# A change to a kernel

A Trainium2 kernel in Tile for eight cores. Each change is traced through the code before it is run; then its result is given, and at the end why.

## The inputs

From the reference program:

~~~python
kernel_name = 'mk_adj_preln_d2_adj_r2_4a18cd'
_drawn_inputs = setup_float32
def setup_float32(seed: int=0):
    np.random.seed(seed)
    _w = jnp.asarray
    def _rec_inputs():
        import jax
        import jax.numpy as jnp
        _gk = jax.random.key(0)
        x = -0.0005207 + 1.001 * jax.random.normal(jax.random.fold_in(_gk, 1), (2048, 256), jnp.float32)
        _w = (1.0 + jnp.arange(2048, dtype=jnp.float32)) ** (-0.5)
        _w = _w / _w.mean()
        _pij = jnp.clip(0.0078125 * _w[:, None] * _w[None, :], 0.0, 1.0)
        _a = jax.random.uniform(jax.random.fold_in(_gk, 2), (2048, 2048)) < _pij
        _af = _a.astype(jnp.float32)
        adj = _af
        return (x, adj)
    x, adj = _rec_inputs()
    def _L0_gnn_setup():
        import jax, jax.numpy as jnp
        import numpy as np
        N = 2048
        INPUT_DIM = 256
        KEY_DIM = 64
        OUT_DIM = 256
        N_HEADS = 8
        IDENTITY_BIAS = 0.01
        MASK_VAL = 1e+16
        def _xavier(key, shape, gain=np.sqrt(2.0)):
            std = gain * np.sqrt(2.0 / (shape[-2] + shape[-1]))
            return jax.random.normal(key, shape, dtype=jnp.float32) * np.float32(std)
        key = jax.random.key(0)
        kx, ka, kk, kq, kv, ko = jax.random.split(key, 6)
        node_matrix = jax.random.normal(kx, (N, INPUT_DIM), dtype=jnp.float32)
        adjacency_matrix = jax.random.bernoulli(ka, 0.01, (N, N)).astype(jnp.float32)
        Wks = _xavier(kk, (N_HEADS, INPUT_DIM, KEY_DIM))
        Wqs = _xavier(kq, (N_HEADS, INPUT_DIM, KEY_DIM))
        Wvs = _xavier(kv, (N_HEADS, INPUT_DIM, KEY_DIM))
        Wo = _xavier(ko, (N_HEADS, KEY_DIM, OUT_DIM))
        return {'node_matrix': node_matrix, 'adjacency_matrix': adjacency_matrix, 'Wks': Wks, 'Wqs': Wqs, 'Wvs': Wvs, 'Wo': Wo}
    _L0_gnn_all = _L0_gnn_setup()
    _L0_gnn_in = {k: v for k, v in _L0_gnn_all.items() if k in ('Wks', 'Wqs', 'Wvs', 'Wo')}
    del _L0_gnn_all
    def _L1_gnn_setup():
        import jax, jax.numpy as jnp
        import numpy as np
        EPS = 1e-08
        key = jax.random.key(0)
        k1, k2, k3, k4 = jax.random.split(key, 4)
        N, IN, OUT = (4096, 256, 256)
        x = jax.random.normal(k1, (N, IN), dtype=jnp.float32)
        adj = jax.random.uniform(k2, (N, N), dtype=jnp.float32)
        W = jax.random.normal(k3, (OUT, IN), dtype=jnp.float32) * (1.0 / np.sqrt(IN))
        b = jax.random.normal(k4, (OUT,), dtype=jnp.float32) * 0.01
        return {'x': x, 'adj': adj, 'W': W, 'b': b}
    _L1_gnn_all = _L1_gnn_setup()
    _L1_gnn_in = {k: v for k, v in _L1_gnn_all.items() if k in ('W', 'b')}
    del _L1_gnn_all
    return {'x': x, 'adj': adj, 'L0_gnn_Wks': _L0_gnn_in['Wks'], 'L0_gnn_Wqs': _L0_gnn_in['Wqs'], 'L0_gnn_Wvs': _L0_gnn_in['Wvs'], 'L0_gnn_Wo': _L0_gnn_in['Wo'], 'L1_gnn_W': _L1_gnn_in['W'], 'L1_gnn_b': _L1_gnn_in['b']}
def setup_float32(seed=0):
    import zlib
    import numpy as np
    out = dict(_drawn_inputs(seed))
    spreads = {}
    factors = {'L1_gnn_b': 8.0}
    for name, (base, spread) in spreads.items():
        noise = np.random.default_rng([zlib.crc32(name.encode()), seed]).standard_normal(out[name].shape)
        drawn = base * np.exp(spread * noise) if base else spread * noise
        out[name] = jnp.asarray(drawn.astype(out[name].dtype))
    for name, factor in factors.items():
        out[name] = (out[name] * factor).astype(out[name].dtype)
    return out
def setup_inputs():
    return {k: jnp.asarray(v).astype(jnp.bfloat16) for k, v in setup_float32(0).items()}
~~~

## The kernel

This version passes the check below.

~~~python
import math
import concourse.bass as bass
from concourse import mybir
BF = mybir.dt.bfloat16
F32 = mybir.dt.float32
ACT = mybir.ActivationFunctionType
ALU = mybir.AluOpType
GROUPS = [list(range(8))]
N, D, H, KD = 2048, 256, 8, 64
ROWS = 256
NP = 4
VW = KD + 1
POOL_MASKS = (5, 7, 10, 12, 15, 17, 20, 22, 24, 27)
VC = 2 * 2 * VW
def input_shard_spec():
    rows = ("core_a", "core_b", "hbm")
    return {"x": (rows, None), "adj": (rows, None)}
def kernel(tc, ins, outs):
    nc = tc.nc
    out = outs[0]
    x_d, adj_d = ins["x"], ins["adj"]
    wk_d, wq_d, wv_d, wo_d = (ins["L0_gnn_" + k] for k in ("Wks", "Wqs", "Wvs", "Wo"))
    w_d, b_d = ins["L1_gnn_W"], ins["L1_gnn_b"]
    pid = nc.vector.partition_id()
    nc.scalar.preload_act_table_set("natural_log_exp_and_others")
    with (
        tc.sbuf_pool(name="const", bufs=1) as cp,
        tc.sbuf_pool(name="work", bufs=3) as wp,
        tc.psum_pool(name="psum", bufs=1) as pp,
    ):
        kr = [cp.tile([128, 8, ROWS], BF, name=f"kr{i}") for i in range(NP)]
        vr = [cp.tile([128, 8, VC], BF, name=f"vr{i}") for i in range(NP)]
        hr = [cp.tile([128, 8, D + 2], BF, name=f"hr{i}") for i in range(2)]
        recs = cp.tile([128, 2, NP, 2], F32, name="recs")
        ones = cp.tile([128, 1], BF, name="ones")
        half = cp.tile([128, 1], F32, name="half")
        orr = [cp.tile([128, 8, D], BF, name=f"orr{i}") for i in range(2)]
        shared = [*kr, *vr, *hr, *orr]
        x_sb = cp.tile([128, 2, 2, D], BF, name="x_sb")
        wl = {nm: cp.tile([128, H, 2 * KD], BF, name="w" + nm) for nm in "kqv"}
        lnd = cp.tile([128, 4], F32, name="lnd")
        wl2 = {nm: cp.tile([128, 2, 2 * KD], BF, name="w2" + nm) for nm in "kq"}
        wr = {nm: [cp.tile([128, 2, n], BF, name=f"r{nm}{n}") for n in (128, 384)] for nm in "kq"}
        adj_sb = [cp.tile([128, N], BF, name=f"adj{t}") for t in range(2)]
        wo_sb = cp.tile([128, NP, 2, D], BF, name="wo_sb")
        wo_mean = cp.tile([128, NP, 1], F32, name="wo_mean")
        ssq = cp.tile([128, 1], F32, name="ssq")
        w_sb = cp.tile([128, 2, D], BF, name="w_sb")
        b_sb = cp.tile([128, D], BF, name="b_sb")
        ident = cp.tile([128, 128], BF, name="ident")
        eyeb = cp.tile([128, 128], BF, name="eyeb")
        eps = cp.tile([128, 2], F32, name="eps")
        ks = [cp.tile([128, ROWS], BF, name=f"ks{i}") for i in range(NP)]
        vs = cp.tile([128, NP, 2, 2, VW], BF, name="vs")
        qz = [cp.tile([128, 2, 2, 128], BF, name=f"qz{c}") for c in range(NP)]
        hn = cp.tile([128, 2, D], BF, name="hn")
        hT = [cp.tile([128, 2, 128], BF, name=f"hT{t}") for t in range(2)]
        AT = [cp.tile([128, 16, 128], BF, name=f"AT{t}") for t in range(2)]
        raw = cp.tile([128, 2, 128], BF, name="raw")
        delta = cp.tile([128, 2, 128], BF, name="delta")
        minus = cp.tile([128, 1], BF, name="minus")
        deg = cp.tile([128, 2], F32, name="deg")
        dis = cp.tile([128, 2], F32, name="dis")
        wT = cp.tile([128, 2, D], BF, name="wT")
        xb = cp.tile([128, 2, D], F32, name="xb")
        def load_w(nm, src, eng, h0, h1):
            dst = wl2[nm] if h1 == 2 else wl[nm]
            eng.dma_start(out=dst[:, 0:h1 - h0, :], in_=src[h0:h1, :, :].rearrange("h (p i) k -> p h (i k)", i=2))
        def reorder_w(nm, part, eng):
            src, n = ((wl2[nm], 2), (wl[nm], 6))[part]
            eng.tensor_copy(out=wr[nm][part][:].rearrange("p i (h k) -> p h i k", h=n),
                            in_=src[:, 0:n, :].rearrange("p h (i k) -> p h i k", i=2))
        def load_adj(t):
            nc.sync.dma_start(out=adj_sb[t][:], in_=adj_d[t * 128:(t + 1) * 128, :])
        def hold(t):
            nc.gpsimd.memset(t, 0.0)
        def layernorm_stats(src, name):
            st = wp.tile([128, 6], F32, name="st" + name)
            nc.vector.bn_stats(st[:], src)
            mv = wp.tile([128, 2], F32, name="mv" + name)
            nc.vector.bn_aggr(mv[:], st[:])
            return mv
        def rsqrt(dst, src, eps_ap):
            ln = wp.tile(list(src.shape), F32, name="ln")
            nc.scalar.activation(ln[:], src, ACT.Ln, bias=eps_ap)
            nc.scalar.activation(dst, ln[:], ACT.Exp, scale=-0.5)
        def slow_rows(t, gather):
            bias = wp.tile([128, N], F32, name="slow_bias", bufs=1)
            adjm = wp.tile([128, N], BF, name="slow_adj", bufs=1)
            nc.vector.tensor_copy(out=adjm[:], in_=adj_sb[t][:])
            own = bass.ds(pid * ROWS + t * 128, 128)
            nc.vector.tensor_tensor(out=adjm[:, own], in0=adjm[:, own], in1=ident[:], op=ALU.max)
            nc.vector.tensor_scalar(out=bias[:], in0=adjm[:], scalar1=-1.0, scalar2=1e16, op0=ALU.add, op1=ALU.mult)
            eye = wp.tile([128, 128], F32, name="slow_eye", bufs=1)
            nc.vector.tensor_scalar_mul(out=eye[:], in0=ident[:], scalar1=0.01)
            nc.vector.tensor_tensor(out=bias[:, own], in0=bias[:, own], in1=eye[:], op=ALU.add)
            x1 = pp.tile([128, D], F32, name="slow_x1", tag="tr")
            nc.tensor.matmul(x1[:], ident[:], x_sb[:, t, 0, :], start=True, stop=False)
            for c in range(NP):
                att = wp.tile([128, 2, KD], BF, name="slow_att")
                for hh in range(2):
                    S = wp.tile([128, N], F32, name="slow_s", bufs=1)
                    for j in range(4):
                        ps = pp.tile([128, 512], F32, name="slow_sc", tag="sc", bufs=3)
                        nc.tensor.matmul(ps[:], qz[c][:, t, hh, :], kr[c][:, 2 * j:2 * j + 2, :].rearrange("p r q -> p (r q)"), start=True, stop=True)
                        cols = slice(512 * j, 512 * j + 512)
                        nc.vector.scalar_tensor_tensor(out=S[:, cols], in0=ps[:], scalar=KD ** -0.5, in1=bias[:, cols],
                                                       op0=ALU.mult, op1=ALU.add)
                    top = wp.tile([128, 1], F32, name="slow_top")
                    nc.vector.tensor_reduce(out=top[:], in_=S[:], axis=mybir.AxisListType.X, op=ALU.max)
                    neg = wp.tile([128, 1], F32, name="slow_neg")
                    nc.vector.tensor_scalar_mul(out=neg[:], in0=top[:], scalar1=-1.0)
                    p = wp.tile([128, N], BF, name="slow_p", bufs=1)
                    nc.scalar.activation(p[:], S[:], ACT.Exp, bias=neg[:])
                    pT = wp.tile([128, 16, 128], BF, name="slow_pt", bufs=1)
                    for g in range(2):
                        tp = pp.tile([128, 8, 128], BF, name="slow_tp", tag="sc", bufs=3)
                        for k in range(8):
                            nc.tensor.transpose(tp[:, k, :], p[:, (8 * g + k) * 128:(8 * g + k + 1) * 128], ident[:])
                        nc.vector.tensor_copy(out=pT[:, 8 * g:8 * g + 8, :], in_=tp[:])
                    a = pp.tile([128, VW], F32, name="slow_av", tag="av")
                    for kt in range(16):
                        o = ((kt % 2) * 2 + hh) * VW
                        nc.tensor.matmul(a[:], pT[:, kt, :], vr[c][:, kt // 2, o:o + VW], start=kt == 0, stop=kt == 15)
                    rec = wp.tile([128, 1], F32, name="slow_rec")
                    nc.vector.reciprocal(rec[:], a[:, KD:VW])
                    nc.vector.tensor_scalar_mul(out=att[:, hh, :], in0=a[:, 0:KD], scalar1=rec[:])
                tp = pp.tile([128, 128], BF, name="slow_atp", tag="sc", bufs=3)
                nc.tensor.transpose(tp[:], att[:].rearrange("p h k -> p (h k)"), ident[:])
                attT = wp.tile([128, 128], BF, name="slow_attT")
                nc.vector.tensor_copy(out=attT[:], in_=tp[:])
                nc.tensor.matmul(x1[:], attT[:], wo_sb[:, c, 0, :], start=False, stop=c == 3)
            mv = layernorm_stats(x1[:], "s")
            ln = wp.tile([128, 1], F32, name="slow_ln")
            nc.scalar.activation(ln[:], mv[:, 1:2], ACT.Ln, bias=eps[:, 0:1])
            sc = wp.tile([128, 1], F32, name="slow_rs")
            nc.scalar.activation(sc[:], ln[:], ACT.Exp, scale=-0.5, bias=lnd[:, 2 + t:3 + t])
            xm = wp.tile([128, D], F32, name="slow_xm")
            nc.vector.tensor_scalar(out=xm[:], in0=x1[:], scalar1=mv[:, 0:1], scalar2=0.0, op0=ALU.subtract, op1=ALU.max)
            h1 = wp.tile([128, D + 2], BF, name="slow_h1")
            nc.vector.memset(h1[:, D:D + 2], 0.0)
            nc.vector.tensor_scalar_mul(out=hn[:, t, :], in0=xm[:], scalar1=sc[:])
            tp = pp.tile([128, 2, 128], BF, name="slow_htp", tag="sc", bufs=3)
            for d in range(2):
                nc.tensor.transpose(tp[:, d, :], hn[:, t, d * 128:(d + 1) * 128], ident[:])
            nc.vector.tensor_copy(out=hT[t][:], in_=tp[:])
            hw = pp.tile([128, D], F32, name="slow_hw", tag="sc", bufs=3)
            for d in range(2):
                nc.tensor.matmul(hw[:], hT[t][:, d, :], wT[:, d, :], start=d == 0, stop=d == 1)
            nc.vector.tensor_copy(out=h1[:, 0:D], in_=hw[:])
            gather(hr[t], h1[:])
            nc.vector.tensor_tensor(out=xb[:, t, :], in0=x1[:], in1=b_sb[:], op=ALU.add)
        with (
            tc.collective(replica_groups=GROUPS, shared_outs=[t[:] for t in shared], sems=len(shared)) as cc,
            tc.manual_schedule(),
        ):
            sem = {id(t): s for t, s in zip(shared, cc.sems)}
            def gather(dst, src):
                inc = cc.remote_dma_broadcast_einops(dst[:], src, remote_sem=sem[id(dst)], repeat="R p f -> S p R f")
                cc.wait_inc(sem[id(dst)], inc, acquire=[dst[:]])
            def warm_up(n, src, tag):
                ps = pp.tile([128, 128], F32, name="warm", tag=tag, bufs=3 if tag == "sc" else 1)
                for _ in range(n):
                    nc.tensor.matmul(ps[:], src, src, start=True, stop=True)
            nc.sync.dma_start(out=x_sb[:, :, 0, :], in_=x_d[:, :].rearrange("(t p) d -> p t d", p=128))
            load_w("k", wk_d, nc.scalar, 0, 2)
            load_w("q", wq_d, nc.scalar, 0, 2)
            load_adj(0)
            load_w("k", wk_d, nc.sync, 2, 8)
            load_w("v", wv_d, nc.scalar, 0, 8)
            nc.gpsimd.memset(ones[:], 1.0)
            nc.gpsimd.memset(half[:], -0.5)
            nc.gpsimd.memset(minus[:], -1.0)
            nc.vector.memset(eps[:, 0:1], 1e-5)
            nc.vector.memset(eps[:, 1:2], 1e-8)
            nc.gpsimd.memset(ident[:], 0.0)
            nc.gpsimd.affine_select(out=ident[:], in_=ident[:], compare_op=ALU.not_equal, fill=1.0, base=0,
                                    pattern=[[-1, 128]], channel_multiplier=1)
            nc.vector.memset(qz[0][:], 0.0)
            nc.gpsimd.memset(vs[:], 1.0)
            for c in range(1, NP):
                nc.gpsimd.memset(qz[c][:], 0.0)
            nc.gpsimd.tensor_scalar(out=eyeb[:], in0=ident[:], scalar1=math.exp(0.01), scalar2=0.0, op0=ALU.mult, op1=ALU.add)
            mvs = [layernorm_stats(x_sb[:, t, 0, :], f"a{t}") for t in range(2)]
            rss = []
            for t in range(2):
                rs = wp.tile([128, 1], F32, name=f"rs{t}")
                rsqrt(rs[:], mvs[t][:, 1:2], eps[:, 0:1])
                rss.append(rs)
            for t in range(2):
                nc.vector.tensor_scalar(out=hn[:, t, :], in0=x_sb[:, t, 0, :], scalar1=mvs[t][:, 0:1], scalar2=rss[t][:],
                                        op0=ALU.subtract, op1=ALU.mult)
            reorder_w("k", 0, nc.vector)
            warm_up(30, qz[0][:, 0, 0, :], "sc")
            for t in range(2):
                hp = pp.tile([128, 2, 128], BF, name="hp", tag="sc", bufs=3)
                for i in range(2):
                    nc.tensor.transpose(hp[:, i, :], hn[:, t, i::2], ident[:])
                nc.vector.tensor_scalar_max(out=hT[t][:], in0=hp[:], scalar1=0.0)
            def project(nm, c):
                ps = pp.tile([128, ROWS], F32, name="pj" + nm, tag="av" if nm == "k" or c == 2 else "tr")
                for t in range(2):
                    for i in range(2):
                        nc.tensor.matmul(ps[:, t * 128:(t + 1) * 128], wr[nm][c > 0][:, i, max(c - 1, 0) * 128:max(c, 1) * 128],
                                         hT[t][:, i, :], start=i == 0, stop=i == 1)
                return ps
            def project_k(c, eng):
                ps = project("k", c)
                if eng is nc.scalar:
                    eng.copy(ks[c][:], ps[:])
                else:
                    eng.tensor_copy(out=ks[c][:], in_=ps[:])
            def project_q(c):
                ps = project("q", c)
                for hh in range(2):
                    r = slice(hh * 64, hh * 64 + 64)
                    nc.vector.tensor_copy(out=qz[c][r, :, hh, :], in_=ps[r, :].rearrange("p (t q) -> p t q", t=2))
            def transpose_adj(t, k0, n, eng, pieces=1):
                ps = pp.tile([128, n, 128], BF, name="tp", tag="tr" if t else "sc", bufs=1 if t else 3)
                for k in range(n):
                    nc.tensor.transpose(ps[:, k, :], adj_sb[t][:, (k0 + k) * 128:(k0 + k + 1) * 128], ident[:])
                m = n // pieces
                for j in range(pieces):
                    dst, src = AT[t][:, k0 + j * m:k0 + (j + 1) * m, :], ps[:, j * m:(j + 1) * m, :]
                    if eng is nc.scalar:
                        eng.copy(dst, src)
                    else:
                        eng.tensor_copy(out=dst, in_=src)
            def diagonal(t):
                return AT[t][:, bass.ds(pid * 2 + t, 1), :]
            def patch_adj(t):
                nc.vector.tensor_copy(out=raw[:, t:t + 1, :], in_=diagonal(t))
                nc.vector.tensor_tensor(out=diagonal(t), in0=raw[:, t:t + 1, :], in1=eyeb[:].unsqueeze(1), op=ALU.max)
            def patch_delta(t):
                nc.vector.tensor_tensor(out=delta[:, t:t + 1, :], in0=diagonal(t), in1=raw[:, t:t + 1, :], op=ALU.subtract)
            def project_v(t, tag):
                ps = pp.tile([128, H, KD], F32, name="vp", tag=tag, bufs=3 if tag == "sc" else 1)
                for i in range(2):
                    nc.tensor.matmul(ps[:], hT[t][:, i, :], wl["v"][:, :, i * KD:(i + 1) * KD],
                                     start=i == 0, stop=i == 1)
                return ps
            def store_v(ps, t, eng):
                dst, src = vs[:, :, t, :, 0:KD], ps[:].rearrange("p (c h) k -> p c h k", c=NP)
                if eng is nc.scalar:
                    eng.copy(dst, src)
                else:
                    eng.tensor_copy(out=dst, in_=src)
            def send_v(c):
                gather(vr[c], vs[:, c, :, :, :].rearrange("p t h w -> p (t h w)"))
            def send_k(c):
                gather(kr[c], ks[c][:])
            def count_degrees(t):
                ps = pp.tile([128, 1], F32, name="dg", tag="tr")
                for kt in range(16):
                    nc.tensor.matmul(ps[:], AT[t][:, kt, :], ones[:], start=kt == 0, stop=False)
                nc.tensor.matmul(ps[:], delta[:, t, :], minus[:], start=False, stop=True)
                return ps
            def store_degrees(t, ps):
                nc.vector.tensor_copy(out=deg[:, t:t + 1], in_=ps[:])
            reorder_w("q", 0, nc.vector)
            project_k(0, nc.scalar)
            send_k(0)
            hold(wl["q"][0:1, 0, 0:1])
            load_w("q", wq_d, nc.sync, 2, 8)
            transpose_adj(0, 0, 8, nc.scalar)
            reorder_w("k", 1, nc.vector)
            project_q(0)
            transpose_adj(0, 8, 8, nc.vector)
            project_k(1, nc.scalar)
            store_v(project_v(0, "tr"), 0, nc.scalar)
            vp1 = project_v(1, "sc")
            patch_adj(0)
            store_v(vp1, 1, nc.vector)
            send_k(1)
            send_v(0)
            hold(adj_sb[1][0:1, 0:1])
            load_adj(1)
            patch_delta(0)
            steps = [(t, c, g) for t in range(2) for c in range(NP) for g in range(4)]
            P, av, atT, wo = {}, {}, {}, {}
            def pieces(s):
                return [slice(0, 4)] if s < 31 else [slice(0, 2), slice(2, 4)]
            def scores(s):
                t, c, g = steps[s]
                ps = pp.tile([128, 4, 2, 128], F32, name="sc", tag="sc", bufs=3)
                for k in range(4):
                    kt = 4 * g + k
                    nc.tensor.matmul(ps[:, k, :, :], kr[c][:, kt // 2, (kt % 2) * 128:(kt % 2) * 128 + 128], qz[c][:, t, :, :],
                                     start=True, stop=True)
                p = wp.tile([128, 4, 2, 128], BF, name="p", bufs=12)
                for k in pieces(s):
                    nc.scalar.activation(p[:, k], ps[:, k], ACT.Exp, scale=KD ** -0.5)
                P[s] = p
            def mask(s):
                t, c, g = steps[s]
                p = P[s]
                m = AT[t][:, 4 * g:4 * g + 4, :].unsqueeze(2).broadcast_to([128, 4, 2, 128])
                for k in pieces(s):
                    eng = nc.gpsimd if s in POOL_MASKS else nc.vector
                    eng.tensor_tensor(out=p[:, k], in0=p[:, k], in1=m[:, k], op=ALU.mult)
            def values(s):
                t, c, g = steps[s]
                p = P.pop(s)
                if g == 0:
                    av[t, c] = pp.tile([128, 2, VW], F32, name="av", tag="tr" if (t, c) == (1, 3) else "av")
                a = av[t, c]
                for k in range(4):
                    kt = 4 * g + k
                    for hh in range(2):
                        o = ((kt % 2) * 2 + hh) * VW
                        nc.tensor.matmul(a[:, hh, :], p[:, k, hh, :], vr[c][:, kt // 2, o:o + VW],
                                         start=kt == 0 and hh == 0, stop=kt == 15, skip_group_check=True)
            def reciprocals(t, c):
                nc.vector.reciprocal(recs[:, t, c, :].unsqueeze(2), av[t, c][:, :, KD:VW])
            def scale_att(t, c, eng):
                a = av.pop((t, c))
                rec = recs[:, t, c, :]
                att = wp.tile([128, 2, KD], BF, name="att")
                if eng is nc.scalar:
                    for hh in range(2):
                        eng.activation(att[:, hh, :], a[:, hh, 0:KD], ACT.Copy, scale=rec[:, hh:hh + 1])
                else:
                    eng.tensor_tensor(out=att[:], in0=a[:, :, 0:KD], in1=rec.unsqueeze(2).broadcast_to([128, 2, KD]), op=ALU.mult)
                atT[t, c] = att
            def normalise(t, c):
                reciprocals(t, c)
                scale_att(t, c, nc.vector)
            def transpose_att(t, c, eng=nc.vector):
                last = t == 1 and c >= 2
                tp = pp.tile([128, 128], BF, name="atp", tag="sc" if last else "tr", bufs=3 if last else 1)
                nc.tensor.transpose(tp[:], atT[t, c][:].rearrange("p h k -> p (h k)"), ident[:])
                attT = wp.tile([128, 128], BF, name="attT", bufs=5)
                if eng is nc.scalar:
                    eng.copy(attT[:], tp[:])
                else:
                    eng.tensor_copy(out=attT[:], in_=tp[:])
                atT[t, c] = attT
            def project_out(t, cs, part=0):
                if t not in wo:
                    wo[t] = pp.tile([128, t + 1, D], F32, name="wo", tag="av" if t else "tr")
                if t == 1 and cs[0] == 0:
                    nc.tensor.matmul(wo[t][:, part, :], ident[:], x_sb[:, t, part, :], start=part == 1, stop=False, skip_group_check=True)
                for c in cs:
                    nc.tensor.matmul(wo[t][:, part, :], atT[t, c][:], wo_sb[:, c, part, :], start=t == 0 and c == 0, stop=c == 3,
                                     skip_group_check=True)
            xT, row = {}, {}
            def project_out_transposed(t, cs):
                if t not in xT:
                    xT[t] = pp.tile([128, 2, 128], F32, name="xT", tag="sc", bufs=3)
                    for d in range(2):
                        nc.tensor.matmul(xT[t][:, d, :], x_sb[:, t, 1, d * 128:(d + 1) * 128], ident[:], start=d == 0, stop=False,
                                         skip_group_check=True)
                for c in cs:
                    for d in range(2):
                        nc.tensor.matmul(xT[t][:, d, :], wo_sb[:, c, 1, d * 128:(d + 1) * 128], atT[t, c][:], start=False, stop=c == 3,
                                         skip_group_check=True)
            def relu_first():
                xm = wp.tile([128, D], BF, name="xm0")
                nc.gpsimd.tensor_scalar(out=xm[:], in0=wo[0][:], scalar1=row[0][:, 0:1], scalar2=0.0, op0=ALU.subtract, op1=ALU.max)
                xT[0] = xm
            def transpose_first():
                ps = pp.tile([128, 2, 128], BF, name="xtp", tag="sc", bufs=3)
                for d in range(2):
                    nc.tensor.transpose(ps[:, d, :], xT[0][:, d * 128:(d + 1) * 128], ident[:])
                xm = wp.tile([128, 2, 128], BF, name="xm")
                nc.scalar.copy(xm[:], ps[:])
                xT[0] = xm
            def relu_rows(t):
                xm = wp.tile([128, 2, 128], BF, name="xm")
                nc.vector.tensor_scalar_max(out=xm[:], in0=xT[t][:], scalar1=0.0)
                xT[t] = xm
            def project_rows(t):
                hw = pp.tile([128, D], F32, name="hw", tag="sc", bufs=3)
                for d in range(2):
                    nc.tensor.matmul(hw[:], xT[t][:, d, :], wT[:, d, :], start=d == 0, stop=d == 1)
                xT[t] = hw
            def keep_rows():
                x1 = cp.tile([128, D], F32, name="x1")
                nc.vector.tensor_tensor(out=x1[:], in0=wo[0][:, 0, :], in1=x_sb[:, 0, 0, :], op=ALU.add)
                wo[0] = x1
            def row_stats(t):
                row[t] = layernorm_stats(wo[t][:], "b")
            def row_scale(t):
                sc = wp.tile([128, 1], F32, name="sc1")
                if t == 0:
                    mv = row[0]
                    ve = wp.tile([128, 1], F32, name="ve")
                    nc.gpsimd.tensor_tensor(out=ve[:], in0=mv[:, 1:2], in1=eps[:, 0:1], op=ALU.add)
                    nc.gpsimd.tensor_tensor(out=ve[:], in0=ve[:], in1=half[:], op=ALU.pow)
                    nc.gpsimd.tensor_tensor(out=sc[:], in0=ve[:], in1=dis[:, 0:1], op=ALU.mult)
                else:
                    sq = wp.tile([128, D], F32, name="sq")
                    nc.scalar.activation(sq[:], wo[1][:, 1, :], ACT.Square, accum_out=ssq[:])
                    ln = wp.tile([128, 1], F32, name="lnv")
                    nc.scalar.activation(ln[:], ssq[:], ACT.Ln, bias=eps[:, 0:1], scale=1.0 / D)
                    nc.scalar.activation(sc[:], ln[:], ACT.Exp, scale=-0.5, bias=lnd[:, 2 + t:3 + t])
                row[t] = sc
            cnts = {}
            def row_counts(t):
                h1 = wp.tile([128, D + 2], BF, name="h1")
                nc.vector.memset(h1[:, D + 1:D + 2], 0.0)
                low = wp.tile([128, 8], F32, name="low")
                rec = recs[:, t, :, :].rearrange("p c h -> p (c h)")
                nc.vector.tensor_scalar(out=low[:], in0=rec, scalar1=1e20, scalar2=None, op0=ALU.is_lt)
                good = wp.tile([128, 8], F32, name="good")
                nc.vector.scalar_tensor_tensor(out=good[:], in0=rec, scalar=1e-30, in1=low[:], op0=ALU.is_gt, op1=ALU.mult,
                                               accum_out=h1[:, D:D + 1])
                cnts[t] = h1
            def row_send(t):
                sc, h1 = row[t], cnts[t]
                if t == 0:
                    nc.scalar.activation(h1[:, 0:D], xT[t][:], ACT.Copy, scale=sc[:])
                else:
                    nc.vector.tensor_scalar_mul(out=h1[:, 0:D], in0=xT[t][:], scalar1=sc[:])
                gather(hr[t], h1[:])
            def restore(t):
                nc.vector.tensor_copy(out=diagonal(t), in_=raw[:, t:t + 1, :])
            def add_bias():
                nc.gpsimd.tensor_tensor(out=xb[:, 0, :], in0=wo[0][:], in1=b_sb[:], op=ALU.add)
                nc.vector.tensor_tensor(out=xb[:, 1, :], in0=wo[1][:, 0, :], in1=b_sb[:], op=ALU.add)
            def degree_scale(t):
                nc.gpsimd.tensor_tensor(out=lnd[:, t:t + 1], in0=deg[:, t:t + 1], in1=eps[:, 1:2], op=ALU.add)
                nc.gpsimd.tensor_tensor(out=dis[:, t:t + 1], in0=lnd[:, t:t + 1], in1=half[:], op=ALU.pow)
            def log_scales():
                nc.scalar.activation(lnd[:, 2:4], dis[:], ACT.Ln)
            G = {}
            def spread(kh, it, Rs):
                if it not in G:
                    G[it] = pp.tile([128, D], F32, name="gps", tag="sc", bufs=3)
                for R in Rs:
                    nc.tensor.matmul(G[it][:], AT[it][:, 2 * R + kh, :], hr[kh][:, R, 0:D],
                                     start=kh == 0 and R == 0, stop=kh == 1 and R == 7)
            def transpose_w():
                ps = pp.tile([128, 2, D], BF, name="wtp", tag="tr")
                for o in range(2):
                    for d in range(2):
                        nc.tensor.transpose(ps[:, d, o * 128:(o + 1) * 128], w_sb[:, o, d * 128:(d + 1) * 128], ident[:])
                nc.vector.tensor_copy(out=wT[:], in_=ps[:])
            def centre_x():
                nc.vector.tensor_scalar(out=x_sb[:, 1, 1, :], in0=x_sb[:, 1, 0, :], scalar1=mvs[1][:, 0:1], scalar2=None,
                                        op0=ALU.subtract)
            def mean_wo(c):
                nc.vector.tensor_reduce(out=wo_mean[:, c, :], in_=wo_sb[:, c, 0, :], axis=mybir.AxisListType.X, op=ALU.add)
            def scale_mean():
                nc.vector.tensor_scalar(out=wo_mean[:], in0=wo_mean[:], scalar1=1.0 / D, scalar2=None, op0=ALU.mult)
            def centre_wo(cs):
                for c in cs:
                    nc.vector.tensor_scalar(out=wo_sb[:, c, 1, :], in0=wo_sb[:, c, 0, :], scalar1=wo_mean[:, c, :], scalar2=None,
                                            op0=ALU.subtract)
            extra = {}
            def at(s, *fns):
                extra.setdefault(s, []).extend(fns)
            def late_loads():
                hold(wo_sb[0:1, 0, 0, 0:1])
                nc.sync.dma_start(out=wo_sb[:, :, 0, :], in_=wo_d[:, :, :].rearrange("(c h2) k o -> (h2 k) c o", h2=2))
                hold(w_sb[0:1, 0, 0:1])
                nc.sync.dma_start(out=w_sb[:], in_=w_d[:, :].rearrange("(t p) d -> p t d", p=128))
                hold(b_sb[0:1, 0:1])
                nc.sync.dma_start(out=b_sb[:], in_=b_d[:].unsqueeze(0).broadcast_to([128, D]))
            at(0, lambda: project_k(2, nc.vector), lambda: send_k(2), lambda: send_v(1), lambda: reorder_w("q", 1, nc.vector))
            at(1, lambda: project_k(3, nc.vector))
            at(2, lambda: project_q(1), lambda: send_k(3), lambda: send_v(2), lambda: send_v(3), late_loads)
            at(9, centre_x)
            for c in range(NP):
                at(18 + c, lambda c=c: mean_wo(c))
            at(17, transpose_w)
            at(21, scale_mean, lambda: last_degrees())
            at(22, lambda: centre_wo([0, 1]))
            at(24, lambda: centre_wo([2, 3]))
            at(4, lambda: project_q(2))
            at(5, lambda: store_degrees(0, count_degrees(0)))
            at(6, lambda: project_q(3))
            for j in range(4):
                at((10, 11, 13, 14)[j], lambda j=j: transpose_adj(1, 4 * j, 4, nc.vector))
            def patch_second():
                patch_adj(1)
            def last_degrees():
                store_degrees(1, count_degrees(1))
            def when(s):
                n = s + (7 if s < 4 else 6 if s < 24 else 5 if s < 26 else 4 if s < 28 else 3 if s < 31 else 2)
                return n + 1 if s % 4 == 0 and 0 < s < 28 else n + (s == 28)
            at(17, lambda: degree_scale(0))
            order = {}
            for s in range(32):
                order.setdefault(when(s), []).append(s)
            order_done = {v for n, vs in order.items() if n < 31 for v in vs}
            for t in range(2):
                for c in range(NP):
                    e = when(16 * t + 4 * c + 3)
                    if t == 1 and c >= 2:
                        continue
                    extra.setdefault(e, []).insert(0, lambda t=t, c=c: normalise(t, c))
                    if (t, c) != (1, 1):
                        at(e + 2, lambda t=t, c=c: transpose_att(t, c))
                    if c == 3:
                        at(e + 3, lambda: project_out(0, [0, 1, 2, 3]))
                        at(e + 4, keep_rows)
                        at(e + 7, lambda: row_stats(0))
            at(16, patch_second)
            at(20, lambda: patch_delta(1))
            for s in range(31):
                scores(s)
                if s == 30:
                    scores(31)
                for v in order.get(s, ()):
                    values(v)
                for f in extra.get(s, ()):
                    f()
                if s >= 2:
                    mask(s - 2)
            relu_first()
            row_scale(0)
            degree_scale(1)
            mask(29)
            transpose_att(1, 1)
            for v in range(24, 28):
                if v not in order_done:
                    values(v)
            reciprocals(1, 2)
            mask(30)
            mask(31)
            values(28)
            transpose_first()
            values(29)
            scale_att(1, 2, nc.scalar)
            values(30)
            values(31)
            project_rows(0)
            row_counts(0)
            restore(0)
            reciprocals(1, 3)
            scale_att(1, 3, nc.vector)
            transpose_att(1, 2, nc.scalar)
            row_send(0)
            log_scales()
            project_out(1, [0, 1], 1)
            project_out_transposed(1, [0])
            transpose_att(1, 3)
            restore(1)
            project_out_transposed(1, [1, 2])
            project_out(1, [2, 3], 1)
            project_out_transposed(1, [3])
            relu_rows(1)
            row_counts(1)
            row_scale(1)
            project_rows(1)
            project_out(1, [0, 1, 2, 3])
            row_send(1)
            add_bias()
            spread(0, 0, range(8))
            spread(0, 1, range(8))
            warm_up(3, ident[:], "tr")
            def finish(t, sums, send):
                ob = wp.tile([128, D], BF, name="ob")
                nc.vector.scalar_tensor_tensor(out=ob[:], in0=sums, scalar=dis[:, t:t + 1], in1=xb[:, t, :],
                                               op0=ALU.mult, op1=ALU.add)
                send(orr[t], ob[:])
            def store(t, eng):
                eng.dma_start(out=out[:, :].rearrange("(r t p) d -> t p r d", t=2, p=128)[t], in_=orr[t][:])
            for t in range(2):
                spread(1, t, range(8))
                finish(t, G[t][:], gather)
            for t in range(2):
                store(t, nc.sync)
            cnt = pp.tile([128, 8], F32, name="cnt", tag="tr")
            for t in range(2):
                nc.tensor.matmul(cnt[0:1, :], ones[:], hr[t][:, :, D], start=t == 0, stop=t == 1)
            total = wp.tile([1, 1], F32, name="total")
            nc.vector.tensor_reduce(out=total[:], in_=cnt[0:1, :], axis=mybir.AxisListType.X, op=ALU.add)
            bad = wp.tile([1, 1], mybir.dt.int32, name="bad")
            nc.vector.tensor_scalar(out=bad[:], in0=total[:], scalar1=8.0 * N - 0.5, scalar2=None, op0=ALU.is_lt)
        ET = mybir.EngineType
        flag = nc.values_load(bad[0:1, 0:1], engines=(ET.PE, ET.DVE, ET.Activation, ET.Pool, ET.SP), min_val=0, max_val=1)
        with tc.If(flag != 0, preferred_fallthrough_block=False):
            with tc.collective(replica_groups=GROUPS, shared_outs=[t[:] for t in (*hr, *orr)], sems=4) as cc:
                sem = {id(t): q for t, q in zip((*hr, *orr), cc.sems)}
                def gather(dst, src):
                    inc = cc.remote_dma_broadcast_einops(dst[:], src, remote_sem=sem[id(dst)], repeat="R p f -> S p R f")
                    cc.wait_inc(sem[id(dst)], inc, acquire=[dst[:]])
                for t in range(2):
                    slow_rows(t, gather)
                for it in range(2):
                    gs = pp.tile([128, D], F32, name="gps", tag="sc", bufs=3)
                    for kt in range(16):
                        nc.tensor.matmul(gs[:], AT[it][:, kt, :], hr[kt % 2][:, kt // 2, 0:D], start=kt == 0, stop=kt == 15)
                    finish(it, gs[:], gather)
                    store(it, nc.scalar)
~~~

## The check

Each version is built for the chip and then run in the instruction-level simulator with its race detector on. The run must end, and the outputs must be finite and agree with the reference within bounds. A version can fail by a data race, a semaphore race, a deadlock, NaN or inf, wrong values, a read of memory that it has not written, or a refusal by the build. The simulator fills memory that was never written with NaN and refuses most reads of bytes that still belong to an earlier tile. Tile gives a tile its slot at its first write; tiles of one tag take their slots in the order in which the code first writes them, while other ready work may be reordered; a deadlock over slots is found when the kernel is built. The race detector takes semaphore waits and drains, with what follows from them, as order. Queue order serves between TensorE's matmuls and transposes, except in the row-tile case below; on another engine it does not order a compute instruction's write after an earlier compute instruction's read, whatever the distance. It also counts as data races, when nothing orders them, two engines on one PSUM bank and 32-partition quadrant, reads included; two matmuls from different row tiles of one tiling mode into one bank and quadrant; and two Pool instructions in which different Q7 cores both read or both write the same 16 partitions, the cores being counted from each operand's start partition. A wait on an engine's compute instruction covers its earlier compute instructions. Most reads of SBUF or PSUM bytes last written under another tensor's name are refused, padding included.

## Change 1, to the kernel above

~~~diff
--- before.py
+++ after.py
@@ -285,8 +285,10 @@
                 ps = pp.tile([128, 4, 2, 128], F32, name="sc", tag="sc", bufs=3)
                 for k in range(4):
                     kt = 4 * g + k
-                    nc.tensor.matmul(ps[:, k, :, :], kr[c][:, kt // 2, (kt % 2) * 128:(kt % 2) * 128 + 128], qz[c][:, t, :, :],
-                                     start=True, stop=True)
+                    for hh in range(2):
+                        r = slice(hh * 64, hh * 64 + 64)
+                        nc.tensor.matmul(ps[:, k, hh, :], kr[c][r, kt // 2, (kt % 2) * 128:(kt % 2) * 128 + 128], qz[c][r, t, hh, :],
+                                         start=True, stop=True)
                 p = wp.tile([128, 4, 2, 128], BF, name="p", bufs=12)
                 for k in pieces(s):
                     nc.scalar.activation(p[:, k], ps[:, k], ACT.Exp, scale=KD ** -0.5)
~~~

### Trace

1. The diff has one hunk, in `scores(s)`. Each k had one matmul with K=128, moving operand `qz[c][:, t, :, :]` (256 columns), writing `ps[:, k, :, :]`. It now has two matmuls with K=64, on partitions 0-63 for hh=0 and 64-127 for hh=1, writing `ps[:, k, 0, :]` and `ps[:, k, 1, :]` (128 columns each). It touches the `sc` tag in PSUM and reads `kr[c]` and `qz[c]`. No semaphore, pool tag, tile shape or wait changes.

2. Shapes and legality. For hh=0 the stationary operand is `kr[c][0:64, kt//2, 128 columns]` and the moving operand is `qz[c][0:64, t, 0, :]`. Both start at partition 0, and the output is [128, 128] from partition 0. For hh=1 both operands start at partition 64. The Trainium skill's TensorE page has the row tile come from where the operands start in SBUF, at 0/32/64/96, so both starts are legal and matched. An output of 128 fp32 columns is 512 bytes and crosses no bank. Nothing here is refused.

3. Values. Does dropping the other 64 rows lose a term? `project_q` writes only `qz[c][r, :, hh, :]` with `r = slice(hh * 64, hh * 64 + 64)`, and the remainder is zero from `memset(qz[c][:], 0.0)`. For hh=0, rows 64-127 contributed zero, and for hh=1, rows 0-63 did. The products are therefore the same. All rows read are written: `ks[c]` is copied over all 128 partitions and broadcast to `kr[c]`, and `qz` is written as before.

4. Accumulation flags. Each matmul has `start=True, stop=True`. The second one clears the written bits of its whole bank on the written quadrants, but not the data, and no later matmul adds onto `ps`. The results of the first half therefore stay. This concern ends without a fault.

5. Banks. `ps` is [128, 4, 2, 128] fp32, so 4*2*128*4 = 4096 bytes per partition, which is two banks. k=0 and k=1 lie in the first bank, at bytes 0-1023 and 1024-2047. k=2 and k=3 lie in the second.

6. First trip, s=0: (t,c,g) = (0,0,0). k=0, hh=0 writes bytes 0-511 of the first bank on partitions 0-127 from rows 0-63. The next instruction, k=0, hh=1, writes bytes 512-1023 of the same bank and all four quadrants from rows 64-127. k=1 then returns to rows 0-63 and after that rows 64-127, still in that bank. k=2 and k=3 repeat the pattern in the second bank. Every step does likewise: s=16 (t=1, c=0, g=0) and s=31 (t=1, c=3, g=3) differ only in indices.

7. Are the two writes ordered? Both matmuls use K=64 and 128 output columns, so they are one tiling mode with row tiles at 0 and 64. Both are TensorE instructions back to back, with no instruction on another engine between them and no semaphore wait. The byte ranges are disjoint, so no dependence on data calls for one, and queue order is all that remains. The check states that queue order serves between TensorE instructions except across row tiles, and it counts two matmuls from different row tiles of one tiling mode into one bank and quadrant as a data race. The Trainium skill's PSUM page agrees about the chip: two TensorE writes from different row tiles of one tiling mode into one bank and quadrant raise the collision error or give wrong sums, and software must keep them apart.

8. Could Tile's own tracking supply the wait? Tile gives a same-bank pair on TensorE queue order only, and it leaves different row tiles to the author, who can give each its own PSUM tile. Here both halves share the tile `ps`, so that protection is absent.

9. Remaining neighbours. The exponent `nc.scalar.activation(p[:, k], ps[:, k], ...)` reads after the matmuls, and its dependence on all eight writes is tracked. For s=31 `pieces` splits the read into k 0-1 and k 2-3, one bank each, as before. Slots of `sc` (bufs=3) are first written in the same order, so no deadlock over slots arises.

10. Weighing. Values, legality, slots and reads of memory all hold. The row-tile conflict of steps 6 and 7 is present from the first score tile and on every schedule, because the two matmuls are adjacent and unsynchronised. The forecast is that the race detector reports a data race between the two halves' matmuls on the first `sc` bank in `scores(0)`.

Verdict before the run: it fails with a data race (chance of passing: 4 in 100).

### Result

The version failed with a data race.

~~~text
concourse.bass_interp.WorkerRaceCondition: Worker process crashed during simulation: 1 (exit code 1), 2 (exit code 1), 3 (exit code 1), 4 (exit code 1), 7 (exit code 1), 8 (exit code 1)
Worker 1 raised bass_rust.PsumBankConflict: PSUM bank conflict (core 0): PE WRITE(sc_309) and the earlier PE WRITE(sc_309) both use PSUM bank 0, partitions 0-31, and nothing orders them: the earlier instruction is PE instruction #134 and engine PE is only synchronized with PE instructions through #100. PSUM collision: two Tensor Engine matmuls from different row tiles (stationary operands at SBUF partitions 0 and 64, tiling mode 64x128) write the same PSUM bank quadrant (partitions 0-127 and 0-127) without ordering. The PE array runs different row tiles of one tiling mode concurrently; on trn2 [cut]
Prior Instruction I-310 :  PE Matmult wait:S[Activation_88]>=6 out=[dt.float32@sc_309_set:[[1024, 128], [1, 128]]] in=[dt.bfloat16@qz0_147_set:[[512, 64], [1, 128]], dt.bfloat16@kr0_106_set:[[2048, 64], [1, 128]]] start_tensor_calc=True stop_tensor_calc=True tile_size=(64, 128) tile_position=(0, 0) ldweights=False  layer=timed_kernel
Current Instruction I-311 :  PE Matmult out=[dt.float32@sc_309_set+128:[[1024, 128], [1, 128]]] in=[dt.bfloat16@qz0_147_set+32896:[[512, 64], [1, 128]], dt.bfloat16@kr0_106_set+131072:[[2048, 64], [1, 128]]] start_tensor_calc=True stop_tensor_calc=True tile_size=(64, 128) tile_position=(64, 0) ldweights=False  layer=timed_kernel
Prior Instruction Traceback:
File "kernel.py", line 504, in kernel
scores(s)
File "kernel.py", line 290, in scores
nc.tensor.matmul(ps[:, k, hh, :], kr[c][r, kt // 2, (kt % 2) * 128:(kt % 2) * 128 + 128], qz[c][r, t, hh, :],
~~~

## Trying a fix

Steps 6 and 7 found it. I-310 (K=64 from partition 0) and I-311 (from partition 64, `+128` columns) both write `sc_309`, PSUM bank 0, in mode 64x128, with PE synchronised only through #100. Each `hh` needs a bank of its own within the two-bank `ps`.

~~~diff
--- before.py
+++ after.py
@@ -283,14 +283,14 @@
             def scores(s):
                 t, c, g = steps[s]
-                ps = pp.tile([128, 4, 2, 128], F32, name="sc", tag="sc", bufs=3)
+                ps = pp.tile([128, 2, 4, 128], F32, name="sc", tag="sc", bufs=3)
                 for k in range(4):
                     kt = 4 * g + k
                     for hh in range(2):
                         r = slice(hh * 64, hh * 64 + 64)
-                        nc.tensor.matmul(ps[:, k, hh, :], kr[c][r, kt // 2, (kt % 2) * 128:(kt % 2) * 128 + 128], qz[c][r, t, hh, :],
+                        nc.tensor.matmul(ps[:, hh, k, :], kr[c][r, kt // 2, (kt % 2) * 128:(kt % 2) * 128 + 128], qz[c][r, t, hh, :],
                                          start=True, stop=True)
                 p = wp.tile([128, 4, 2, 128], BF, name="p", bufs=12)
                 for k in pieces(s):
-                    nc.scalar.activation(p[:, k], ps[:, k], ACT.Exp, scale=KD ** -0.5)
+                    nc.scalar.activation(p[:, k], ps[:, :, k, :].rearrange("p h k q -> p k h q"), ACT.Exp, scale=KD ** -0.5)
                 P[s] = p
             def mask(s):
~~~

With `hh` outermost, each half of `ps` is 4*128*4 = 2048 bytes, one bank, so a bank sees one row tile per score tile. A reused slot waits for the exponents that read it, which follow all eight matmuls. The tile stays at two banks and `p` keeps its layout. The main risk is the permuted read with three free dimensions over two banks, which the build might refuse; `store_v` already gives ScalarE three free dimensions on its output. A pass is likely. Chance of passing: 88 in 100.

The patched version passed the check.

The pass confirms that `hh` outermost closes the fault and that the permuted read builds; the patched version was not run on a chip. It cures the fault and keeps the 64-row split. At s=31 each exponent piece now reads both banks, so the first gives up its overlap with the k=2 and k=3 matmuls. "A reused slot waits for the exponents that read it" is too narrow: `hp`, `tp` and `vp` tiles also use `sc` slots.

## Why change 1 failed

TensorE queue order does not serve between different row tiles of one tiling mode that write one bank and quadrant, even at disjoint columns. The check states this rule, and so does the Trainium skill's PSUM page. Before the change each matmul spanned all 128 rows, so there was one row tile and queue order was enough. A chip would be harmed: that page reports error 1004 for such pairs at four or more fp32 columns per matmul, and these write 128.

The trace in hindsight. Step 7 decided it, with the bank arithmetic of step 5 and the pair of step 6. Step 8, that the builder would add no wait, was drawn from the stated rule, and the message bears it out. The failing run also shows that the build accepted the 64-row operands of step 2 and found no deadlock over slots, as step 9 said. It did not reach the final values. The patched version did, with the same operands and flags, so its pass supports steps 3 and 4. The one bank per piece at s=31 in step 9 holds for the original and the failing layout, not for the patched one.

To carry over. Queue order alone does not allow matmuls from different row tiles of one tiling mode to write the same PSUM bank and 32-partition quadrant, and disjoint columns do not help. Where such outputs span the same quadrants, as here, give each row tile its own bank or put a real wait between the matmuls.
